# Cross-attention followed by a gated feed-forward with shared and routed blocks

A Trainium2 kernel in raw Bass, and a series of changes to it. Each change is traced through the code, then its result is given.

The kernel runs attention over four blocks of 512 tokens, then a gated feed-forward over two halves of 1024 tokens, each half looping over nine pairs of 128-wide hidden blocks, the last pair being the routed one. In the second phase ScalarE normalises tiles into `xn`, TensorE transposes them, ScalarE copies the result into `xs0`, `xs1` or slots 2 and 3 of `xn`, block differences are formed in `xs0` or `xs1`, and blocks and differences are split into high and low parts in `x7_h` and `x7_l`. GpSimd forms the weight block sums in `raw` and splits them into `w_h` and `w_l`; TensorE computes seven block products per hidden block, and VectorE and ScalarE combine them into the gated hidden values. VectorE adds the down products into `xa`, scaling the routed pair by row 0 of `comb`. The engines run their own queues and are ordered only by counting semaphores, on which each consumer waits for a computed total.

## The inputs

The reference program's inputs, by name, type and shape:

~~~text
x: float32 [8, 256, 512]
ctx_2048: float32 [8, 256, 512]
g_xattn: float32 [1]
g_ffn: float32 [1]
L0_xattn_Wq: float32 [512, 512]
L0_xattn_Wk: float32 [128, 512]
L0_xattn_Wv: float32 [128, 512]
L0_xattn_Wfc: float32 [512, 512]
L0_xattn_bfc: float32 [512]
L0_ffn_router_weight: float32 [8, 512]
L0_ffn_sh_gate: float32 [2048, 512]
L0_ffn_sh_up: float32 [2048, 512]
L0_ffn_sh_down: float32 [512, 2048]
L0_ffn_r_gate: float32 [256, 512]
L0_ffn_r_up: float32 [256, 512]
L0_ffn_r_down: float32 [512, 256]
~~~

## The kernel

This version passes the check below. Parts that the changes do not touch are left out, as marked.

~~~python
import numpy as np
import concourse.bass as bass
from concourse import mybir
from contextlib import ExitStack
B, S, D = 8, 256, 512
HEADS, GROUPS, DH = 32, 8, 16
SHARED, ROUTED, EXPERTS = 2048, 256, 8
P = 128
T = B * S
DC = D // P
BLOCK = 2 * S
BLOCKS = T // BLOCK
TILES = BLOCK // P
HC = P // DH
CHUNKS = HEADS // HC
STEPS = 2 * CHUNKS
RH = HEADS // GROUPS
KV = GROUPS * DH
UNITS = 8
CONSTS = 2
SM = P // 2 + 1
MROW = SM
ST = MROW + 1
VW = 32
FBLOCKS = (SHARED + ROUTED) // P
PAIRS = FBLOCKS // 2
HALVES = 2
HTILES = T // P // HALVES
HTOK = T // HALVES
EPS = 1e-5
S1, S2, S3, S4, A11, A12, A22, A21 = range(8)
B22, B11, B21, T1, T2, T3, T4 = range(7)
TERMS = {1: (A11, B11), 2: (A12, B21), 3: (S4, B22), 4: (A22, T4), 5: (S1, T1), 6: (S2, T2), 7: (S3, T3)}
SLOT = 2 * P
def build(nc, x, ctxT, wq, wk, wv, wfc, bfc, g_x, g_f, w_gu, w_dn, w_r, out):
    f32, f32r = mybir.dt.float32, mybir.dt.float32r
    ALU, ACT, AX = mybir.AluOpType, mybir.ActivationFunctionType, mybir.AxisListType
    q_scr = nc.dram_tensor("q_scr", (2, BLOCKS, CHUNKS, P, BLOCK), f32, kind="Internal").ap()
    k_scr = nc.dram_tensor("k_scr", (2, BLOCKS, P, BLOCK), f32, kind="Internal").ap()
    with ExitStack() as ctx:
        def sem(name):
            return ctx.enter_context(nc.semaphore(name))
        def sb(name, shape, dt=f32, where=ctx):
            return where.enter_context(nc.sbuf_tensor(name, shape, dt))
# ... lines 45 to 101 left out
        x7_l = sb("x7_l", [P, 7, 2, BLOCK], f32r)
        w_h0 = sb("w_h0", [P, 7, SLOT], f32r)
        w_l0 = sb("w_l0", [P, 7, SLOT], f32r)
        r1 = sb("r1", [P, BLOCK])
        raw1 = sb("raw1", [P, 8, SLOT])
        w_h1 = sb("w_h1", [P, 7, SLOT], f32r)
        w_l1 = sb("w_l1", [P, 7, SLOT], f32r)
        u2 = sb("u2", [P, BLOCK])
        u3 = sb("u3", [P, BLOCK])
# ... lines 111 to 117 left out
        dn_l = sb("dn_l", [P, 2, D], f32r)
        xs1 = sb("xs1", [P, TILES - 1, 8, SLOT])
        logT = sb("logT", [P, BLOCK])
        strips = sb("strips", [P, TILES, EXPERTS])
# ... lines 122 to 125 left out
        bank = [ctx.enter_context(nc.psum_tensor(f"bank{i}", [P, 512], f32)) for i in range(8)]
        STB, OTB, TPB, PJ = bank[2:4], bank[4], bank[5], bank[6:8]
        Y = bank[4:8]
# ... lines 129 to 155 left out
        rs2_ok, nm2_ok = sem("rs2_ok"), sem("nm2_ok")
        xn2_ok, x2_tr, x2_cp, t_ok, x7_hi, x7_ok = (sem("xn2_ok"), sem("x2_tr"), sem("x2_cp"), sem("t_ok"), sem("x7_hi"),
                                                    sem("x7_ok"))
        sums, gu_hi, gu_ok, dn_hi, dn_ok = sem("sums"), sem("gu_hi"), sem("gu_ok"), sem("dn_hi"), sem("dn_ok")
        full = {k: sem(f"full{k}") for k in TERMS}
# ... lines 161 to 163 left out
        y_full, acc_ok = sem("y_full"), sem("acc_ok")
        wr_ok, lg_mm, lg_cp, lg_tr, lg_ok, top_ok, comb_ok, e_ok, order = (
            sem("wr_ok"), sem("lg_mm"), sem("lg_cp"), sem("lg_tr"), sem("lg_ok"), sem("top_ok"), sem("comb_ok"),
            sem("e_ok"), sem("order"))
        LOTS = (0, TILES, (BLOCKS - 1) * TILES, BLOCKS * TILES)
        def sm_banks(n):
            return 4 if isinstance(n, int) and n < 2 else 2
        def x_bank(tb, j):
            return bank[j] if isinstance(tb, int) and tb == 0 else PJ[j % 2]
        def split_unit(s):
            return 5 if s in (3, 6, 7) else 4
        def tile_at(half, k):
            return HTILES * half + k // 2 + 4 * (k % 2)
        def slot_of(half, j):
            return xs1[:, j - 1, :, :] if half and j else xs0[:, :, :]
        def staged(j):
            return xn[:, 2:4, :].rearrange("p a (b k) -> p (a b) k", k=SLOT) if j % 2 else xs0[:, 0:4, :]
        def xn_slot(half, k):
            return xn[:, k % 4 if half else k % 2, :]
        block = ctx.enter_context(nc.Block())
        def blocks(eng, body):
            body(0, True, False)
            with eng.Fori(1, BLOCKS - 1) as t:
                body(t, False, False)
            body(BLOCKS - 1, False, True)
        def pairs(eng, body):
            for half in range(HALVES):
                body(half, 0)
                with eng.Fori(1, PAIRS - 1) as m:
                    body(half, m)
                body(half, PAIRS - 1)
        X7_ORDER = (B11, T2, B21, T3, T1, T4, B22)
        LAST_BANK = (4, 5, 6, 7, 1, 0, 4, 5)
        LAST_ADDED = ((0, 1, 4, 5, 6, 7, 2, 3), tuple(range(HTILES)))
        def is_at(m, value):
            return isinstance(m, int) and m == value
        @block.sync
        def _(sp):
            def r(ap):
                return ap.bitcast(f32)
            def load_cx(tb, c):
                if not (isinstance(tb, int) and tb == 0 and c < 2):
                    sp.wait_ge(cx_split, DC * tb + c - 1)
                sp.dma_start(cx_raw[:, c % 2, :], ctxT[tb, c, :, :]).then_inc(in_cx[c % 2], 16)
            def write_q_high(tb, oc):
                sp.wait_ge(q_hi, CHUNKS * tb + oc + 1)
                sp.dma_start(q_scr[0, tb, oc, :, :], r(qx_h[:, oc % 2, :])).then_inc(q_wr[oc], 16)
            def write_q_low(tb, oc):
                sp.wait_ge(q_lo, CHUNKS * tb + oc + 1)
                sp.dma_start(q_scr[1, tb, oc, :, :], r(qx_l[:, oc % 2, :])).then_inc(q_wr[oc], 16)
            def read_q(tb, bb, c, n, fresh):
                if not fresh:
                    sp.wait_ge(st_full, UNITS * n)
                sp.wait_ge(q_wr[c], 32 * (tb + 1))
                for row, part in ((0, 0), (DH, 0), (2 * DH, 1)):
                    src = q_scr[part, tb, c, :, bb * S:(bb + 1) * S].rearrange("(h d) q -> d h q", d=DH)
                    sp.dma_start(r(q_st[row:row + DH, c, :, :]), src).then_inc(q_rd[c], 16)
            def write_k(tb):
# ... lines 222 to 225 left out
            def read_k(tb, bb):
                sp.wait_ge(k_wr, 32 * (tb + 1))
                for row, part in ((0, 0), (DH, 1), (2 * DH, 0)):
                    src = k_scr[part, tb, :, bb * S:(bb + 1) * S].rearrange("(g d) s -> d g s", d=DH)
                    sp.dma_start(r(k_st[row:row + DH, bb, :, :]), src).then_inc(k_rd[bb], 16)
            def put_max(n, slot):
# ... lines 232 to 309 left out
            def load_dn(g, f):
                sp.dma_start(dnraw[:, f, :], w_dn[bass.ds(g, 1), :, :].rearrange("a p k -> p (a k)")).then_inc(in_dn[f], 16)
# ... lines 312 to 319 left out
            def ahead(m, n):
                return (2 * m + n) % FBLOCKS if isinstance(m, int) else 2 * m + n
            def pair(half, m):
                M = PAIRS * half + m
                at_end = half == HALVES - 1 and is_at(m, PAIRS - 1)
                sp.wait_ge(gu_ok, 2 * M + 2)
                if not at_end:
                    load_gu(ahead(m, 3), 1)
                    for f in range(2):
                        sp.wait_ge(dn_ok, 2 * M + 1 + f)
                        load_dn(ahead(m, 2 + f), f)
                    if not (half == HALVES - 1 and is_at(m, PAIRS - 2)):
                        sp.wait_ge(gu_ok, 2 * M + 3)
                        load_gu(ahead(m, 4), 0)
                if is_at(m, PAIRS - 1):
                    for i, j in enumerate(LAST_ADDED[half]):
                        sp.wait_ge(acc_ok, HTILES * M + i + 1)
                        sp.dma_start(o_v[HTILES * half + j], xa[:, HTILES * half + j, :]).then_inc(stored, 16)
# ... lines 338 to 345 left out
        def _(pool):
            g = nc.gpsimd
            def cx_low(tb, c):
                pool.wait_ge(cx_hi, DC * tb + c + 1)
                g.tensor_tensor(cx_l[:, c % 2, :], cx_raw[:, c % 2, :], cx_h[:, c % 2, :].bitcast(f32),
                                ALU.subtract).then_inc(cx_split, 1)
            def root(lot, a, b):
                g.tensor_scalar(rstd[:, lot, a:b], mv[:, lot, a:b, 1], EPS, 0.0, ALU.add, ALU.add).then_inc(var_ok, 1)
# ... lines 354 to 376 left out
            def body(t, first, last):
                for s in range(STEPS):
                    n = STEPS * t + s
                    if last:
                        continue
                    if s in (1, 3):
                        cx_low(t + 1, s - 1)
                        cx_low(t + 1, s)
                    if first and s == 4:
                        deviations(2)
                    if s == 4:
                        add_bias(t + 1)
            blocks(pool, body)
            N = STEPS * BLOCKS
            def roots2(lot, a, b):
                pool.wait_ge(ln2_var, b)
                root(1, a, b)
                pool.wait_ge(var_ok, lot + len(LOTS))
                g.tensor_tensor(rstd[:, 1, a:b], rstd[:, 1, a:b], power[:, 0:b - a], ALU.pow).then_inc(rs2_ok, 1)
            def differences(k):
                at, b = xs0, staged(k)
                pool.wait_ge(x2_cp, 2 * k + 2)
                if k > 0:
                    pool.wait_ge(x7_ok, k)
                g.tensor_tensor(at[:, 1 + T1, :], b[:, 0, :], b[:, 1 + B11, :], ALU.subtract).then_inc(t_ok, 1)
                g.tensor_tensor(at[:, 1 + T3, :], b[:, 1 + B22, :], b[:, 0, :], ALU.subtract).then_inc(t_ok, 1)
                pool.wait_ge(t_ok, 4 * k + 1)
                g.tensor_tensor(at[:, 1 + T2, :], b[:, 1 + B22, :], at[:, 1 + T1, :], ALU.subtract).then_inc(t_ok, 1)
                pool.wait_ge(t_ok, 4 * k + 3)
                g.tensor_tensor(at[:, 1 + T4, :], b[:, 1 + B21, :], at[:, 1 + T2, :], ALU.subtract).then_inc(t_ok, 1)
            def split_x(j):
                if j == 0:
                    pool.wait_ge(q_pr, CHUNKS * BLOCKS)
                    pool.wait_ge(cx_used, DC * BLOCKS)
                    pool.wait_ge(k_wr, 32 * BLOCKS)
                    pool.wait_ge(v_cp, BLOCKS)
                sl = slice(j * P, (j + 1) * P)
                blocks_v = staged(j)[:, 1:4, :].rearrange("p a (c q) -> p a c q", c=2)
                sums_v = xs0[:, 4:8, :].rearrange("p a (c q) -> p a c q", c=2)
                hi, lo = x7_h[:, :, :, sl], x7_l[:, :, :, sl]
                pool.wait_ge(t_ok, 4 * j + 4)
                g.tensor_copy(hi[:, 0:3], blocks_v)
                g.tensor_copy(hi[:, 3:7], sums_v).then_inc(x7_hi, 1)
                pool.wait_ge(x7_hi, j + 1)
                g.tensor_tensor(lo[:, 0:2], blocks_v[:, 0:2], hi[:, 0:2].bitcast(f32), ALU.subtract)
                g.tensor_tensor(lo[:, 2:3], blocks_v[:, 2:3], hi[:, 2:3].bitcast(f32), ALU.subtract)
                g.tensor_tensor(lo[:, 3:5], sums_v[:, 0:2], hi[:, 3:5].bitcast(f32), ALU.subtract)
                g.tensor_tensor(lo[:, 5:7], sums_v[:, 2:4], hi[:, 5:7].bitcast(f32), ALU.subtract).then_inc(x7_ok, 1)
            def block_sums(G, f, after):
                w = raw[f]
                if after:
                    pool.wait_ge(gu_ok, G - 1)
                if isinstance(G, int):
                    pool.wait_ge(in_gu[f], 16 * (G // 2 + 1))
                else:
                    pool.wait_ge(in_gu[f], 8 * (G - f) + 16)
                g.tensor_tensor(w[:, S1, :], w[:, A21, :], w[:, A22, :], ALU.add).then_inc(sums, 1)
                g.tensor_tensor(w[:, S3, :], w[:, A11, :], w[:, A21, :], ALU.subtract).then_inc(sums, 1)
                pool.wait_ge(sums, 4 * G + 1)
                g.tensor_tensor(w[:, S2, :], w[:, S1, :], w[:, A11, :], ALU.subtract).then_inc(sums, 1)
                pool.wait_ge(sums, 4 * G + 3)
                g.tensor_tensor(w[:, S4, :], w[:, A12, :], w[:, S2, :], ALU.subtract).then_inc(sums, 1)
            def split_gu(G, f):
                if isinstance(G, int) and G < 2:
                    pool.wait_ge(st_full, UNITS * (N - 2) if G == 0 else UNITS * N)
                else:
                    pool.wait_ge(full[3], G - 1)
                pool.wait_ge(sums, 4 * G + 4)
                pool.sem_inc(pool_waits)
                g.tensor_copy(w_h[f][:, :, :], raw[f][:, 0:7, :]).then_inc(gu_hi, 1)
                pool.wait_ge(gu_hi, G + 1)
                for part in (slice(0, 2), slice(2, 4), slice(4, 6), slice(6, 7)):
                    last = g.tensor_tensor(w_l[f][:, part, :], raw[f][:, part, :], w_h[f][:, part, :].bitcast(f32),
                                           ALU.subtract)
                last.then_inc(gu_ok, 1)
            def split_dn(G, f, M):
                pool.wait_ge(in_dn[f], 16 * M + 16)
                if not is_at(M, 0):
                    pool.wait_ge(y_full, HTILES * M)
                pool.sem_inc(pool_waits)
                g.tensor_copy(dn_h[:, f, :], dnraw[:, f, :]).then_inc(dn_hi, 1)
                pool.wait_ge(dn_hi, G + 1)
                g.tensor_tensor(dn_l[:, f, :], dnraw[:, f, :], dn_h[:, f, :].bitcast(f32), ALU.subtract).then_inc(dn_ok, 1)
            roots2(0, 0, HTILES)
            block_sums(0, 0, False)
            for j in range(TILES):
                differences(j)
# ... lines 464 to 466 left out
            def pair(half, m):
                M = PAIRS * half + m
                at_end = half == HALVES - 1 and is_at(m, PAIRS - 1)
                split_gu(2 * M + 1, 1)
                if not at_end:
                    block_sums(2 * M + 2, 0, True)
                for f in range(2):
                    split_dn(2 * M + f, f, M)
                if not at_end:
                    split_gu(2 * M + 2, 0)
                    block_sums(2 * M + 3, 1, True)
                if half == 0 and is_at(m, 0):
                    roots2(1, HTILES, 2 * HTILES)
                if half == 0 and is_at(m, PAIRS - 1):
                    pool.wait_ge(x7_ok, TILES + 8)
            pairs(pool, pair)
        @block.scalar
        def _(act):
            def copy(out, in_):
                return nc.scalar.activation(out, in_, ACT.Copy)
            def normalise(lot, i, to):
                tile = xa[:, bass.ds(i, 1), :].rearrange("p a d -> p (a d)")
                return nc.scalar.activation(to, tile, ACT.Identity,
                                            bias=nmr[:, lot, bass.ds(i, 1)], scale=rstd[:, lot, bass.ds(i, 1)])
            def xn_tile(tb, j):
                if not (isinstance(tb, int) and tb == 0):
                    act.wait_ge(x_tr, TILES * (tb - 1) + j + 1)
                if j == 0:
                    act.wait_ge(nm_ok, tb + 1 if isinstance(tb, int) and tb < 2 else len(LOTS) - 1)
                normalise(0, TILES * tb + j, xn[:, j, :]).then_inc(xn_ok, 1)
            def cx_high(tb, c):
                act.wait_ge(in_cx[c % 2], 16 * (2 * tb + c // 2 + 1))
# ... lines 499 to 536 left out
            def wq_high(half):
                act.wait_ge(in_wq, 16)
                w = slice(half * DC * D // 2, (half + 1) * DC * D // 2)
                copy(wq_h[:, :, :].rearrange("p c n -> p (c n)")[:, w], wq_raw[:, w]).then_inc(w_hi, 1)
            act.wait_ge(in_wkv, 32)
# ... lines 542 to 571 left out
            def a_high(n, c, batch):
                act.wait_ge(at_ok, n + 1)
                last_batch = isinstance(batch, int) and batch == B - 1
                if isinstance(n, int) and n == 0:
                    act.wait_ge(wfc_ok, 1)
                if last_batch:
                    for oc in (2, 3):
                        act.wait_ge(q_wr[oc], 32 * BLOCKS)
                elif not (isinstance(batch, int) and batch == 0):
                    act.wait_ge(f_mm, 2 * batch)
                copy(a_split(True, last_batch)[:, c, :], aT[:, :]).then_inc(a_hi, 1)
            def x2_tile(half, k):
                if k == 0:
                    act.wait_ge(nm2_ok, half + 1)
                    act.wait_ge(x_tr, T // P)
                if half:
                    act.wait_ge(x2_tr, HTILES + k - 3)
                elif k >= 2:
                    act.wait_ge(x2_tr, k - 1)
                if half and k == 0:
                    act.wait_ge(x7_ok, TILES)
                normalise(1, tile_at(half, k), xn_slot(half, k)).then_inc(xn2_ok, 1)
            def x2_copy(half, k, source):
                act.wait_ge(x2_tr, HTILES * half + k + 1)
                if half == 0 and k >= 4:
                    act.wait_ge(x7_ok, k // 2 - 1)
                to = slot_of(half, k // 2) if half else staged(k // 2)
                lot = to[:, 0:2, :] if k % 2 else to[:, 1 + B11:2 + B21, :]
                copy(lot.rearrange("p a k -> p (a k)"), source[:, :]).then_inc(x2_cp, 1)
            def body(t, first, last):
                nx = t + 1
                for s in range(STEPS):
                    n = STEPS * t + s
                    for u in range(UNITS):
                        p = u // 2
                        act.wait_ge(st_full, UNITS * n + u + 1)
                        if u % 2 == 0 and not (first and s == 0):
                            act.wait_ge(pv_ok, 4 * (n - 1) + p + 1)
                        nc.scalar.activation(probs[:, p, 2 * (u % 2):2 * (u % 2) + 2, :],
                                             STB[u % 2][:, :].rearrange("p (r q) -> p r q", r=2),
                                             ACT.Exp, scale=float(DH) ** -0.5).then_inc(exp_ok, 1)
                        if s == 0 and u == 2 and not last:
                            x_high(nx, 0)
                        if u == 2 and (not last or s + 1 < STEPS):
                            m_copy(n + 1)
                        if u == split_unit(s) and not (first and s == 0):
# ... lines 618 to 665 left out
            def quad(G, M, f, prior, turn):
                act.wait_ge(full[1], G + 1)
                if not is_at(G, 0):
                    act.wait_ge(u3_ok, G)
                copy(r1[:, :], bank[0][:, :]).then_inc(r1_ok, 1)
                if prior:
                    high(G - 1, M, 1 - f, 1)
                act.wait_ge(full[2], G + 1)
                if not is_at(G, 0):
                    act.wait_ge(hid_ok[0], G)
                nc.scalar.activation(s0[:, :], bank[0][:, :], ACT.Silu).then_inc(s0_ok, 1)
                if turn and f == 0:
                    for k in range(4):
                        x2_tile(1, k)
                    for k in range(4):
                        x2_copy(1, k, Y[k])
                    for k in range(4, HTILES):
                        x2_tile(1, k)
                if turn and f == 1:
                    for k in range(4, HTILES):
                        x2_copy(1, k, Y[k - 4])
                high(G, M, f, 0)
                act.wait_ge(c12_ok, G + 1)
                nc.scalar.activation(bank[2][:, :], c12[:, :], ACT.Silu).then_inc(s1_ok, 1)
            def x7_first_high():
                act.wait_ge(t_ok, 8 * TILES)
                act.wait_ge(full[3], FBLOCKS)
                hi = x7_h[:, :, :, :].rearrange("p a c q -> p (a c) q")[:, :, 0:P]
                copy(hi, xs0[:, 1:8, :].rearrange("p a (c q) -> p (a c) q", c=2)).then_inc(x7_hi, 1)
            def x7_rest_high(b, c):
                copy(x7_h[:, b, c, P:].rearrange("p (j q) -> p j q", q=P),
                     xs1[:, :, 1 + b, c * P:(c + 1) * P]).then_inc(x7_hi, 1)
            def pair(half, m):
                M = PAIRS * half + m
                turn = half == 0 and is_at(m, PAIRS - 1)
                quad(2 * M, M, 0, not is_at(m, 0), turn)
                quad(2 * M + 1, M, 1, True, turn)
                if is_at(m, 0):
                    act.wait_ge(comb_ok, 5 * half + 1)
                    nc.scalar.activation(comb[:, 1, :], comb[:, 0, :], ACT.Tanh, scale=0.5).then_inc(e_ok, 1)
                if is_at(m, PAIRS - 1):
                    high(2 * M + 1, M, 1, 1)
                if turn:
                    x7_first_high()
                    for b in X7_ORDER:
                        for c in range(2):
                            x7_rest_high(b, c)
            pairs(act, pair)
        @block.vector
        def _(dve):
            v = nc.vector
            def low(out, psum, high):
                return v.tensor_tensor(out, psum, high.bitcast(f32), ALU.subtract)
            def aggregate(lot, i, done):
                v.bn_aggr(mv[:, lot, i, :], stats[:, i, :]).then_inc(done, 1)
            def x_low(tb, j):
                dve.wait_ge(x_hi, TILES * tb + j + 1)
                sl = slice(j * P, (j + 1) * P)
                low(xnT_l[:, :, sl], x_bank(tb, j)[:, :].rearrange("p (c q) -> p c q", c=DC),
                    xnT_h[:, :, sl]).then_inc(x_lo, 1)
            def q_low(tb, oc):
                dve.wait_ge(q_hi, CHUNKS * tb + oc + 1)
                low(qx_l[:, oc % 2, :], PJ[(oc + 1) % 2][:, :], qx_h[:, oc % 2, :]).then_inc(q_lo, 1)
# ... lines 729 to 739 left out
            def tile_of(f):
                return xa[:, bass.ds(f, 1), :].rearrange("p a d -> p (a d)")
# ... lines 742 to 762 left out
            def tile_stats(i):
                v.bn_stats(stats[:, i, :], xa[:, i, :]).then_inc(ln1_stats, 1)
# ... lines 765 to 783 left out
            v.tensor_tensor(wkv_l[:, :, :, :].rearrange("p a c n -> p (a c n)"), wkv_raw,
                            wkv_h[:, :, :, :].rearrange("p a c n -> p (a c n)").bitcast(f32),
                            ALU.subtract).then_inc(wkv_ok, 1)
            cx_low(0)
            cx_low(1)
# ... lines 789 to 894 left out
            N = STEPS * BLOCKS
# ... lines 896 to 898 left out
            a_low(N - 1, CHUNKS - 1, True)
            def add(out, psum, part):
                return v.tensor_tensor(out, psum[:, :], part[:, :], ALU.add)
            def h_low(G, f, run):
                dve.wait_ge(h_hi[run], G + 1)
                at = slice(run * BLOCK, (run + 1) * BLOCK)
                v.tensor_tensor(hT_l[:, f, at], hid[run][:, :], hT_h[:, f, at].bitcast(f32),
                                ALU.subtract).then_inc(h_lo[run], 1)
            def accumulate(half, M, j, source, routed):
                dve.wait_ge(y_full, HTILES * M + j + 1)
                scale = comb[:, 0, j:j + 1] if routed else tgf[:, :]
                tile = xa[:, HTILES * half + j, :]
                v.scalar_tensor_tensor(tile, source[:, :], scale, tile, ALU.mult, ALU.add).then_inc(acc_ok, 1)
            def differences(j):
                at = slot_of(1, j)
                run0, run1 = Y[2 * j % 4], Y[(2 * j + 1) % 4]
                k = TILES + j
                dve.wait_ge(x2_cp, 2 * k + 2)
                v.tensor_tensor(at[:, 1 + T1, :], run1[:, 0:SLOT], at[:, 1 + B11, :], ALU.subtract).then_inc(t_ok, 1)
                v.tensor_tensor(at[:, 1 + T3, :], run1[:, SLOT:], at[:, 0, :], ALU.subtract).then_inc(t_ok, 1)
                dve.wait_ge(t_ok, 4 * k + 1)
                v.tensor_tensor(at[:, 1 + T2, :], run1[:, SLOT:], at[:, 1 + T1, :], ALU.subtract).then_inc(t_ok, 1)
                dve.wait_ge(t_ok, 4 * k + 3)
                v.tensor_tensor(at[:, 1 + T4, :], run0[:, SLOT:], at[:, 1 + T2, :], ALU.subtract).then_inc(t_ok, 1)
            def logits(half):
                dve.wait_ge(lg_mm, half + 1)
                v.tensor_copy(logT[:, :], bank[4][:, :]).then_inc(lg_cp, 1)
            def top_two(half):
# ... lines 927 to 937 left out
                dve.wait_ge(top_ok, HTILES * (half + 1))
                v.tensor_tensor(comb[:, 0, :], top[:, :, 1], top[:, :, 0], ALU.subtract).then_inc(comb_ok, 1)
            def weights(half):
                dve.wait_ge(e_ok, half + 1)
                v.tensor_scalar(comb[:, 2, :], comb[:, 1, :], -0.5, 0.5, ALU.mult, ALU.add).then_inc(comb_ok, 1)
                v.tensor_scalar(comb[:, 3, :], comb[:, 1, :], 0.5, 0.5, ALU.mult, ALU.add).then_inc(comb_ok, 1)
                dve.wait_ge(comb_ok, 5 * half + 3)
                v.tensor_reduce(comb[:, 4, :], comb[:, 2:4, :].rearrange("p a j -> p j a"), AX.X, ALU.add).then_inc(comb_ok, 1)
                dve.wait_ge(comb_ok, 5 * half + 4)
                v.tensor_scalar(comb[:, 0, :], comb[:, 4, :], tgf[:, :], None, ALU.mult).then_inc(comb_ok, 1)
                dve.wait_ge(comb_ok, 5 * half + 5)
            def quad(half, m, f):
                M = PAIRS * half + m
                G = 2 * M + f
                opening = half == 0 and is_at(m, 0)
                closing = half == 0 and is_at(m, PAIRS - 1)
                after_turn = half == 1 and is_at(m, 0) and f == 0
                dve.wait_ge(r1_ok, G + 1)
                dve.wait_ge(full[6], G + 1)
                add(u2[:, :], bank[1], r1).then_inc(u2_ok, 1)
                if f or not is_at(m, 0):
                    h_low(G - 1, 1 - f, 1)
                if after_turn:
                    accumulate(0, M - 1, 6, bank[LAST_BANK[6]], True)
                dve.wait_ge(full[7], G + 1)
                add(u3[:, :], bank[1], r1).then_inc(u3_ok, 1)
                if opening and f == 0:
                    f_sum(BLOCKS - 1, 1, 0)
                    f_sum(BLOCKS - 1, 1, 1)
                if after_turn:
                    for j in (7, 2, 3):
                        accumulate(0, M - 1, j, bank[LAST_BANK[j]], True)
                if f == 0 and not is_at(m, 0):
                    for j in range(HTILES):
                        accumulate(half, M - 1, j, Y[j % 4], False)
                        if j == 3 and is_at(m, PAIRS - 1):
                            weights(half)
                if is_at(m, 0):
                    if f == 0:
                        logits(half)
                    else:
                        top_two(half)
                dve.wait_ge(full[5], G + 1)
                dve.wait_ge(u3_ok, G + 1)
                add(c22[:, :], bank[2], u3).then_inc(c22_ok, 1)
                if closing:
                    differences(2 * f)
                dve.wait_ge(full[4], G + 1)
                add(bank[3][:, :], bank[3], u3).then_inc(c21_ok, 1)
                dve.wait_ge(s0_ok, G + 1)
                dve.wait_ge(c21_ok, G + 1)
                v.tensor_tensor(bank[3][:, :], bank[3][:, :], s0[:, :], ALU.mult).then_inc(hid_ok[0], 1)
                if closing:
                    differences(2 * f + 1)
                dve.wait_ge(full[3], G + 1)
                if not is_at(G, 0):
                    dve.wait_ge(s1_ok, G)
                add(c12[:, :], bank[2], u2).then_inc(c12_ok, 1)
                h_low(G, f, 0)
                dve.wait_ge(s1_ok, G + 1)
                dve.wait_ge(c22_ok, G + 1)
                v.tensor_tensor(bank[2][:, :], bank[2][:, :], c22[:, :], ALU.mult).then_inc(hid_ok[1], 1)
                if opening and f == 0:
                    f_stats(BLOCKS - 1, 1, 0)
                    f_stats(BLOCKS - 1, 1, 1)
            def x7_first_low():
                dve.wait_ge(x7_hi, TILES + 1)
                hi = x7_h[:, :, :, :].rearrange("p a c q -> p (a c) q")[:, :, 0:P]
                lo = x7_l[:, :, :, :].rearrange("p a c q -> p (a c) q")[:, :, 0:P]
                v.tensor_tensor(lo, xs0[:, 1:8, :].rearrange("p a (c q) -> p (a c) q", c=2), hi.bitcast(f32),
                                ALU.subtract).then_inc(x7_ok, 1)
            def x7_rest_low(i, c):
                b = X7_ORDER[i]
                dve.wait_ge(x7_hi, TILES + 2 + 2 * i + c)
                hi = x7_h[:, b, c, P:].rearrange("p (j q) -> p j q", q=P)
                lo = x7_l[:, b, c, P:].rearrange("p (j q) -> p j q", q=P)
                v.tensor_tensor(lo, xs1[:, :, 1 + b, c * P:(c + 1) * P], hi.bitcast(f32), ALU.subtract).then_inc(x7_ok, 1)
            def pair(half, m):
                M = PAIRS * half + m
                quad(half, m, 0)
                quad(half, m, 1)
                if half == 0 and is_at(m, 0):
                    dve.wait_ge(ln2_stats, T // P)
                    for i in range(HTILES, T // P):
                        aggregate(1, i, ln2_var)
                    norm2_rows(1, HTILES, T // P)
                if is_at(m, PAIRS - 1):
                    h_low(2 * M + 1, 1, 1)
                    if half == 0:
                        for j in (0, 1):
                            accumulate(half, M, j, bank[LAST_BANK[j]], True)
                        x7_first_low()
                        for i in range(len(X7_ORDER)):
                            for c in range(2):
                                x7_rest_low(i, c)
                            if i == 1:
                                for j in (4, 5):
                                    accumulate(half, M, j, bank[LAST_BANK[j]], True)
                    else:
                        for j in range(HTILES):
                            accumulate(half, M, j, bank[LAST_BANK[j]], True)
            pairs(dve, pair)
        @block.tensor
        def _(pe):
            mm = nc.tensor.matmul
            N = STEPS * BLOCKS
            def three(out, a_h, a_l, b_h, b_l, start, stop, onto=False):
                mm(out, a_h, b_l, start=start, stop=False, skip_group_check=onto)
                mm(out, a_l, b_h, start=False, stop=False, skip_group_check=onto)
                return mm(out, a_h, b_h, start=False, stop=stop, skip_group_check=onto)
            def tr(out, in_):
                return nc.tensor.transpose(out, in_, ident[:, :])
            def x_job(tb, j):
                pe.wait_ge(xn_ok, TILES * tb + j + 1)
                for c in range(DC):
                    last = tr(x_bank(tb, j)[:, c * P:(c + 1) * P], xn[:, j, c * P:(c + 1) * P])
                last.then_inc(x_tr, 1)
            def q_part(tb, oc, c):
                if c == 0:
                    pe.wait_ge(x_lo, TILES * (tb + 1))
                w = slice(oc * P, (oc + 1) * P)
                last = three(PJ[(oc + 1) % 2][:, :], wq_h[:, c, w], wq_l[:, c, w], xnT_h[:, c, :], xnT_l[:, c, :],
                             c == 0, c == DC - 1)
                if c == DC - 1:
                    last.then_inc(q_pr, 1)
            def kv_part(tb, a, c):
# ... lines 1064 to 1066 left out
                if a == 1:
                    last.then_inc(cx_used, 1)
                elif c == DC - 1:
                    last.then_inc(k_pr, 1)
            def vt_job(tb, bb):
                pe.wait_ge(v_cp, tb + 1)
                for kt in range(S // P):
                    last = tr(PJ[(bb + 1) % 2][:, kt * P:(kt + 1) * P], vT[:, bb * S + kt * P:bb * S + (kt + 1) * P])
                last.then_inc(vt_tr, 1)
            def f_part(t, bb, qt, c, last_batch=False):
                if qt == 0:
                    pe.wait_ge(a_lo, STEPS * t + CHUNKS * bb + c + 1)
                w = slice(qt * P, (qt + 1) * P)
                a_h, a_l = a_split(True, last_batch), a_split(False, last_batch)
                last = three(PJ[qt][:, :], a_h[:, c, w], a_l[:, c, w], wfc_h[:, c, :], wfc_l[:, c, :],
# ... lines 1082 to 1101 left out
            def pv_unit(n, p, bb, c):
                g2, kt = p // 2, p % 2
                pe.wait_ge(exp_ok, UNITS * n + 2 * p + 2)
                if p == 0 and not (isinstance(n, int) and n == 0):
                    pe.wait_ge(ob_ok, n)
                for r in range(RH):
                    last = mm(OTB[32 * r:32 * r + VW, g2 * S:(g2 + 1) * S], vals[:, bb, kt, 2 * c + g2, :],
                              probs[:, p, r, :], start=kt == 0, stop=kt == 1)
                last.then_inc(pv_ok, 1)
            def mt_job(n, par):
                pe.wait_ge(max_ok, UNITS * n + UNITS)
                tr(TPB[0:16, 0:P], mcol[:, par, :]).then_inc(mt_tr, 1)
            def x2_job(half, k, to):
                pe.wait_ge(xn2_ok, HTILES * half + k + 1)
                for c in range(DC):
                    last = tr(to[:, c * P:(c + 1) * P], xn_slot(half, k)[:, c * P:(c + 1) * P])
                last.then_inc(x2_tr, 1)
            pe.wait_ge(ident_ok, 1)
            pe.wait_ge(wkv_ok, 1)
            for c in range(DC):
                kv_part(0, 0, c)
                kv_part(0, 1, c)
                if c > 0:
                    x_job(0, c - 1)
            x_job(0, DC - 1)
            pe.wait_ge(wq_ok, 2)
            def q_job(oc, done, count):
                pe.wait_ge(done, count)
                for c in range(DC):
                    q_part(0, oc, c)
            q_job(0, v_cp, 1)
# ... lines 1133 to 1146 left out
            def body(t, first, last):
                nx = t + 1
                for s in range(STEPS):
# ... lines 1150 to 1153 left out
                    be, ce = e % STEPS // CHUNKS, e % CHUNKS
                    look = not last or e < STEPS
                    for u in range(UNITS):
                        if look:
# ... lines 1158 to 1167 left out
                        if u == 5:
                            if c == 0:
                                pe.wait_ge(vt_cp, 2 * t + bb + 1)
                            for p in (0, 1):
                                pv_unit(n, p, bb, c)
                        if u == 2 and (not last or s + 1 < STEPS):
                            pe.wait_ge(mt_cp, n + 1)
                            if last and 2 <= s <= 5:
                                pe.wait_ge(x2_cp, 2 * (s - 1))
                            mt_job(n + 1, (s + 1) % 2)
                        part = u % 4
                        if s == 0 and not last:
                            if u == 1:
# ... lines 1181 to 1185 left out
                        if s == 0 and u >= 4 and not first:
                            if u == 4 and last:
                                pe.wait_ge(q_lo, CHUNKS * t + 4)
                            if u == 4 and not last:
                                pe.wait_ge(x_lo, TILES * nx + 1)
                            f_part(t - 1, 1, 0, part)
                        if s == 1 and u < 4 and not first:
                            if u == 0 and last:
# ... lines 1194 to 1263 left out
            for p in (2, 3):
                pv_unit(N - 1, p, 1, CHUNKS - 1)
            def product(k, f, to, onto, turned=False):
                a, b = TERMS[k]
                if turned:
                    pe.wait_ge(x7_ok, TILES + 3 + 2 * X7_ORDER.index(b))
                for c in range(2):
                    w = slice(c * P, (c + 1) * P)
                    last = three(to[:, :], w_h[f][:, a, w], w_l[f][:, a, w], x7_h[:, b, c, :], x7_l[:, b, c, :],
                                 not onto and c == 0, c == 1, onto)
                last.then_inc(full[k], 1)
            def down_part(M, j, f, to):
                tok = slice(j * P, (j + 1) * P)
                last = three(to[:, :], hT_h[:, f, tok], hT_l[:, f, tok], dn_h[:, f, :], dn_l[:, f, :], f == 0, f == 1)
# ... lines 1278 to 1299 left out
            def down_last(half, M):
# ... lines 1301 to 1305 left out
                if half == 0:
                    pe.wait_ge(x2_cp, T // P - 2)
                    pe.wait_ge(t_ok, 8 * TILES - 4)
                for j in (4, 5, 0, 1, 2, 3):
                    if j == 2 and half == 0:
                        pe.wait_ge(x2_cp, T // P)
                        pe.wait_ge(t_ok, 8 * TILES)
                    if j < 4:
                        down_bank(M, j)
# ... lines 1315 to 1324 left out
            def logits(half):
                pe.wait_ge(wr_ok, 2)
                if half == 0:
                    pe.wait_ge(ob_ok, N)
                else:
                    pe.wait_ge(x7_ok, TILES + 1 + 2 * len(X7_ORDER))
                    pe.wait_ge(acc_ok, HTILES * PAIRS - 3)
                for c in range(2):
                    for part in (x7_l, x7_h):
                        for strip, (b, chunk) in enumerate(((B11, c), (B21, 2 + c), (T1, c), (B22, 2 + c))):
                            last = mm(bank[4][32 * strip:32 * strip + 32, :], wr[:, chunk, :], part[:, b, c, :].bitcast(f32),
                                      start=c == 0 and part is x7_l, stop=c == 1 and part is x7_h)
                last.then_inc(lg_mm, 1)
# ... lines 1338 to 1346 left out
            def quad(half, m, f):
                M = PAIRS * half + m
                G = 2 * M + f
                opening = half == 0 and is_at(m, 0) and f == 0
                turned = half == 1 and is_at(m, 0) and f == 0
                pe.wait_ge(gu_ok, G + 1)
                if opening:
                    pe.wait_ge(max_ok, UNITS * N)
                else:
                    pe.wait_ge(s0_ok, G)
                if turned:
                    pe.wait_ge(acc_ok, HTILES * M - 4)
                product(1, f, bank[0], False, turned)
                if not opening:
                    pe.wait_ge(u3_ok, G)
                product(6, f, bank[1], False, turned)
                pe.wait_ge(r1_ok, G + 1)
                product(2, f, bank[0], True, turned)
                pe.wait_ge(u2_ok, G + 1)
                product(7, f, bank[1], True, turned)
                if opening:
                    for qt in range(2):
                        f_part(BLOCKS - 1, 1, qt, DC - 1, True)
                if f == 0 and not is_at(m, 0):
                    down(half, M - 1)
                if is_at(m, 0):
                    if f == 0:
                        logits(half)
                    else:
                        logits_turn(half)
                if half == 0 and is_at(m, PAIRS - 1) and f == 1:
                    pe.wait_ge(x2_cp, HTILES + 4)
                    pe.wait_ge(t_ok, 6 * TILES)
                    for k in range(4, HTILES):
                        x2_job(1, k, Y[k - 4])
                if opening:
                    pe.wait_ge(exp_ok, UNITS * N)
                else:
                    pe.wait_ge(h_lo[1], G)
                product(5, f, bank[2], False, turned)
                if half == 0 and is_at(m, PAIRS - 1) and f == 0:
                    pe.wait_ge(acc_ok, HTILES * M)
                    for k in range(4):
                        x2_job(1, k, Y[k])
                if not opening:
                    pe.wait_ge(h_lo[0], G)
                product(4, f, bank[3], False, turned)
                pe.wait_ge(c22_ok, G + 1)
                product(3, f, bank[2], True, turned)
            def pair(half, m):
                if half == 0 and is_at(m, 0):
                    pe.wait_ge(x7_ok, TILES)
                quad(half, m, 0)
                quad(half, m, 1)
                if is_at(m, PAIRS - 1):
                    down_last(half, PAIRS * half + m)
# ... lines 1403 to 1408 left out
_OUT = (B, S, D)
def kernel(**inputs):
    import concourse.bacc as bacc
    from concourse.bass_utils import run_bass_kernel_spmd
    def arr(name):
        return np.asarray(inputs[name])
    def rows(w):
        return np.ascontiguousarray(w.T.reshape(w.shape[1] // P, P, w.shape[0]).transpose(1, 0, 2)).reshape(P, -1)
# ... lines 1417 to 1437 left out
    args = {k: nc.dram_tensor(k, v.shape, mybir.dt.from_np(v.dtype), kind="ExternalInput").ap()
            for k, v in arrays.items()}
    out = nc.dram_tensor("out", (T, D), mybir.dt.float32, kind="ExternalOutput").ap()
# ... lines 1441 to 1444 left out
~~~

## The check

Each version is built for the chip and then run in the instruction-level simulator with its race detector on. The run must end, and the outputs must be finite and agree with the reference within bounds. A version can fail by a data race (a PSUM bank conflict among them), a semaphore race, a deadlock, NaN or inf, wrong values, a read of memory that it has not written, or a refusal by the build. The simulator fills memory that was never written with NaN and refuses most reads of bytes that still belong to an earlier tile.

## Change 1, to the kernel above

~~~diff
--- before.py
+++ after.py
@@ -396,8 +396,6 @@
             def differences(k):
                 at, b = xs0, staged(k)
                 pool.wait_ge(x2_cp, 2 * k + 2)
-                if k > 0:
-                    pool.wait_ge(x7_ok, k)
                 g.tensor_tensor(at[:, 1 + T1, :], b[:, 0, :], b[:, 1 + B11, :], ALU.subtract).then_inc(t_ok, 1)
                 g.tensor_tensor(at[:, 1 + T3, :], b[:, 1 + B22, :], b[:, 0, :], ALU.subtract).then_inc(t_ok, 1)
                 pool.wait_ge(t_ok, 4 * k + 1)
@@ -445,7 +443,7 @@
                 pool.sem_inc(pool_waits)
                 g.tensor_copy(w_h[f][:, :, :], raw[f][:, 0:7, :]).then_inc(gu_hi, 1)
                 pool.wait_ge(gu_hi, G + 1)
-                for part in (slice(0, 2), slice(2, 4), slice(4, 6), slice(6, 7)):
+                for part in (slice(0, 2), slice(2, 4), slice(4, 6), slice(6, 7)) if is_at(G, 0) else (slice(0, 7),):
                     last = g.tensor_tensor(w_l[f][:, part, :], raw[f][:, part, :], w_h[f][:, part, :].bitcast(f32),
                                            ALU.subtract)
                 last.then_inc(gu_ok, 1)
@@ -970,8 +968,6 @@
                 if f == 0 and not is_at(m, 0):
                     for j in range(HTILES):
                         accumulate(half, M - 1, j, Y[j % 4], False)
-                        if j == 3 and is_at(m, PAIRS - 1):
-                            weights(half)
                 if is_at(m, 0):
                     if f == 0:
                         logits(half)
@@ -1014,6 +1010,8 @@
                 v.tensor_tensor(lo, xs1[:, :, 1 + b, c * P:(c + 1) * P], hi.bitcast(f32), ALU.subtract).then_inc(x7_ok, 1)
             def pair(half, m):
                 M = PAIRS * half + m
+                if is_at(m, PAIRS - 1):
+                    weights(half)
                 quad(half, m, 0)
                 quad(half, m, 1)
                 if half == 0 and is_at(m, 0):
~~~

The change drops the `x7_ok` wait from the Pool engine's `differences`, writes `w_l` in one subtraction except at `G` 0, and moves `weights` ahead of the last pair's quads. Two things are to be checked: whether `split_x` has finished reading the sums in `xs0` before the next `differences` overwrites them, and whether `comb` row 0 has no pending reader when `weights` rewrites it.

`split_x(0)` issues two copies, waits for `x7_hi` 1, then issues four subtractions; the third reads `sums_v[:, 0:2]`, slots 4 and 5 of `xs0`, and only the fourth raises `x7_ok`. `differences(1)` writes `at[:, 1 + T1, :]`, slot 4, after `pool.wait_ge(x2_cp, 4)`. Copies 2 and 3, which supply that count, go to `staged(1)` inside `xn`. Their only wait in `x2_copy` is on `x2_tr`, because the `x7_ok` wait there begins at `k >= 4`. So nothing carries the end of `split_x(0)` to this write: GpSimd has waited only as far as the copies behind `x7_hi`. The write of slot 4 races with the third subtraction's read.

The Trainium skill's page "GPSIMD Engine Reference" says each core starts an instruction after its share of the one before. Here each core overwrites only its own partitions, so a chip likely keeps this order; the check requires a wait or an explicit drain.

For `comb`, `weights` waits for `e_ok`, raised by the tanh that reads row 0, and the half's routed `accumulate` calls come later. That place holds.

Verdict: it fails with a data race.

Result: the version failed with a data race.

~~~text
RaceCondition: Single-core race (core 0)
WRITE(xs0) without proper synchronization with prior op READ(xs0) which is Pool instruction #59, but this WRITE is only synchronized with Pool instructions through #56.
Prior Instruction I-823 :  PL TensorTensor out=[dt.float32r@x7_l_set+3072:[[7168, 128], [512, 4], [1, 128]]] in=[dt.float32@xs0_set+1024:[[2048, 128], [1, 512]], dt.float32@x7_h_set+3072:[[7168, 128], [512, 4], [1, 128]]] op=AluOpType.subtract 
Current Instruction I-826 :  PL TensorTensor wait:S[x2_cp]>=4 out=[dt.float32@xs0_set+1024:[[2048, 128], [1, 256]]] in=[dt.float32@xn_set+1024:[[2048, 128], [1, 256]], dt.float32@xn_set+1536:[[2048, 128], [1, 256]]] op=AluOpType.subtract  update:S[t_ok]++1
~~~

## Change 2, to the kernel above

~~~diff
--- before.py
+++ after.py
@@ -445,7 +445,7 @@
                 pool.sem_inc(pool_waits)
                 g.tensor_copy(w_h[f][:, :, :], raw[f][:, 0:7, :]).then_inc(gu_hi, 1)
                 pool.wait_ge(gu_hi, G + 1)
-                for part in (slice(0, 2), slice(2, 4), slice(4, 6), slice(6, 7)):
+                for part in (slice(0, 2), slice(2, 4), slice(4, 6), slice(6, 7)) if is_at(G, 0) else (slice(0, 7),):
                     last = g.tensor_tensor(w_l[f][:, part, :], raw[f][:, part, :], w_h[f][:, part, :].bitcast(f32),
                                            ALU.subtract)
                 last.then_inc(gu_ok, 1)
@@ -970,8 +970,6 @@
                 if f == 0 and not is_at(m, 0):
                     for j in range(HTILES):
                         accumulate(half, M - 1, j, Y[j % 4], False)
-                        if j == 3 and is_at(m, PAIRS - 1):
-                            weights(half)
                 if is_at(m, 0):
                     if f == 0:
                         logits(half)
@@ -1014,6 +1012,8 @@
                 v.tensor_tensor(lo, xs1[:, :, 1 + b, c * P:(c + 1) * P], hi.bitcast(f32), ALU.subtract).then_inc(x7_ok, 1)
             def pair(half, m):
                 M = PAIRS * half + m
+                if is_at(m, PAIRS - 1):
+                    weights(half)
                 quad(half, m, 0)
                 quad(half, m, 1)
                 if half == 0 and is_at(m, 0):
~~~

The change writes `w_l` in `split_gu` with one subtraction for every `G` but 0, and moves `weights` from inside `quad` to the start of each half's last pair. Two things are to be checked: whether the tanh result in `comb` is ready and `comb` row 0 free at the new place of `weights`, and whether `gu_ok` signals that all of `w_l[f]` is written.

ScalarE issues the tanh into `comb[:, 1, :]` at the end of pair 0, after `comb_ok` reaches 5 * half + 1, and raises `e_ok` to half + 1. `weights(half)`, now at the head of pair 8, starts with `dve.wait_ge(e_ok, half + 1)`, and nothing in pair 8 is needed for that tanh. The tanh was also the reader of row 0's difference, so it has finished. The accumulates of pair 7's products, issued after the new place, pass `False` and scale by `tgf`; those that read row 0 pass `True` and follow the quads. Half 0's remaining routed ones run in half 1's first quad, ahead of `top_two(1)`. One call per half keeps `comb_ok` at 5 and 10. The place holds.

For G above 0, `slice(0, 7)` is the only trip, so one subtraction writes all seven blocks of `w_l[f]` and carries the increment. It follows `pool.wait_ge(gu_hi, G + 1)`, when all of `w_h[f]` is in place. `gu_ok` becomes G + 1 once per call, which is what `pe.wait_ge(gu_ok, G + 1)` expects.

Verdict: it passes the check.

Result: the version passed the check.

## Change 3, on top of change 2

~~~diff
--- before.py
+++ after.py
@@ -445,7 +445,7 @@
                 pool.sem_inc(pool_waits)
                 g.tensor_copy(w_h[f][:, :, :], raw[f][:, 0:7, :]).then_inc(gu_hi, 1)
                 pool.wait_ge(gu_hi, G + 1)
-                for part in (slice(0, 2), slice(2, 4), slice(4, 6), slice(6, 7)) if is_at(G, 0) else (slice(0, 7),):
+                for part in (slice(0, 2), slice(2, 4), slice(4, 6), slice(6, 7)):
                     last = g.tensor_tensor(w_l[f][:, part, :], raw[f][:, part, :], w_h[f][:, part, :].bitcast(f32),
                                            ALU.subtract)
                 last.then_inc(gu_ok, 1)
~~~

The change returns `split_gu` to four subtractions into `w_l` for every `G`, leaving `weights` at the start of the last pair. Two things are to be checked: whether the one `gu_ok` increment, on the last of the four, covers the three before it, and whether the four slices together cover all seven blocks of `w_l[f]`.

Each of the four `tensor_tensor` calls spans all 128 partitions, so a Q7 core serves the same 16 partitions in each. The Trainium skill's page "GPSIMD Engine Reference" states that a core begins its next instruction after its share of the one before, and that an instruction completes when all eight cores have finished reading and writing. `last` is rebound on every trip, so `last.then_inc(gu_ok, 1)` sits on the fourth call alone. When it fires, every core has done its share of all four. One call of `split_gu` adds one, and `pe.wait_ge(gu_ok, G + 1)` admits the products only after that.

The slices are 0:2, 2:4, 4:6 and 6:7, which is 2 + 2 + 2 + 1 = 7 blocks with each start equal to the previous stop. The same `part` indexes `raw[f]`, `w_h[f]` and `w_l[f]`, and `w_h[f]` is complete because `pool.wait_ge(gu_hi, G + 1)` precedes the loop. Block 7 of `raw[f]` is `A21`, which no entry of `TERMS` uses. All of `w_l[f]` is written before TensorE reads it.

Verdict: it passes the check.

Result: the version passed the check.
